# A change to a kernel

A Trainium2 kernel in raw Bass. Each change is traced through the code before it is run; then its result is given, and at the end why.

## The inputs

From the reference program:

~~~python
kernel_name = 'mk_xattn_ffn_d2_seqx_r4_6bf1f6'
~~~

The reference program's inputs, by name, type and shape:

~~~text
x: float32 [16, 128, 512]
ctx_2048: float32 [16, 128, 512]
L0_xattn_Wi: float32 [1536, 16]
L0_xattn_bi: float32 [16]
L0_xattn_Wf: float32 [1536, 16]
L0_xattn_bf: float32 [16]
L0_xattn_ln_scale: float32 [512]
L0_ffn_rms_weight: float32 [512]
L0_ffn_router_w: float32 [512, 8]
L0_ffn_w_gate: float32 [8, 512, 256]
L0_ffn_w_up: float32 [8, 512, 256]
L0_ffn_w_down: float32 [8, 256, 512]
L0_ffn_sw_gate: float32 [512, 256]
L0_ffn_sw_up: float32 [512, 256]
L0_ffn_sw_down: float32 [256, 512]
L1_xattn_q_w: float32 [512, 2048]
L1_xattn_q_b: float32 [2048]
L1_xattn_k_w: float32 [512, 2048]
L1_xattn_k_b: float32 [2048]
L1_xattn_v_w: float32 [512, 2048]
L1_xattn_v_b: float32 [2048]
L1_xattn_ki_w: float32 [512, 2048]
L1_xattn_ki_b: float32 [2048]
L1_xattn_vi_w: float32 [512, 2048]
L1_xattn_vi_b: float32 [2048]
L1_xattn_o_w: float32 [2048, 512]
L1_xattn_o_b: float32 [512]
L1_xattn_nq_s: float32 [2048]
L1_xattn_nkt_s: float32 [2048]
L1_xattn_nki_s: float32 [2048]
L1_ffn_weight: float32 [512, 512]
L1_ffn_bias: float32 [512]
~~~

## The kernel

This version passes the check below. Parts that the changes do not touch are left out, as marked.

~~~python
from contextlib import ExitStack
import numpy as np
import concourse.bass as bass
from concourse import mybir
F32 = mybir.dt.float32
F32R = mybir.dt.float32r
BF16 = mybir.dt.bfloat16
U32 = mybir.dt.uint32
ALU = mybir.AluOpType
ACT = mybir.ActivationFunctionType
AX = mybir.AxisListType.X
P = 128
B, S, D = 16, 128, 512
# ... lines 14 to 50 left out
class Phase:
# ... lines 52 to 71 left out
    def hold(self, eng, sem):
        eng.sem_inc(sem, 1)
# ... lines 74 to 77 left out
def three_passes(nc, out, lead_l, trail_l, lead_r, trail_r, first, last):
    nc.tensor.matmul(out, lead_l, lead_r, start=first, stop=False)
    nc.tensor.matmul(out, lead_l, trail_r, start=False, stop=False)
    return nc.tensor.matmul(out, trail_l, lead_r, start=False, stop=last)
class RowStats:
# ... lines 83 to 98 left out
    def root(self, act):
        act.wait_ge(self.aggregated, 1)
        self.nc.scalar.activation(self.K.rstd[:], self.K.mv[:, :, 1], ACT.Sqrt, bias=self.K.eps5[:, 0:1]
# ... lines 102 to 120 left out
def values_and_gates(nc, K, M, A, E1, x_split, lead, trail, keep, a, v_dram, tail_dram, split_dram, xn_dram, ct_dram, g_dram):
    with Phase(nc, "values") as ph:
# ... lines 123 to 146 left out
        bias = sb("bias", [64, 1])
# ... lines 148 to 162 left out
        product, even_done, odd_done = sem("product"), sem("even_done"), sem("odd_done")
# ... lines 164 to 174 left out
        ps = K.ps
# ... lines 176 to 178 left out
        def _(sp):
# ... lines 180 to 203 left out
            sp.dma_start(bias[0:H0, :], a["L0_xattn_bi"].rearrange("(h a) -> h a", a=1)).then_inc(gates_loaded, 16)
            sp.dma_start(bias[32:32 + H0, :], a["L0_xattn_bf"].rearrange("(h a) -> h a", a=1)).then_inc(gates_loaded, 16)
# ... lines 206 to 214 left out
            for u in range(UNITS):
# ... lines 216 to 233 left out
                if u in AHEAD_AT:
                    if u == AHEAD_AT[0]:
                        sp.wait_ge(x_product, (G - 1) * C + 1)
                        sp.wait_ge(split_stored, 2 * G * 16)
                        sp.wait_ge(product, OPENS[-2])
# ... lines 239 to 278 left out
        def _(pool):
            own = Own(pool, own_pool)
            nc.gpsimd.memset(w_gate[:], 0.0)
            nc.gpsimd.memset(bias[:], 0.0).then_inc(cleared, 1)
# ... lines 283 to 286 left out
            for q in range(1, QUADS):
                pool.wait_ge(raw_loaded, 16 * q)
                if q > 1:
                    pool.wait_ge(product, OPENS[q - 1])
# ... lines 291 to 302 left out
        def _(act):
            def turn_lead(t):
                g, c = divmod(t, C)
                act.wait_ge(turned, t + 1)
                nc.scalar.activation(lead[:, g, c], ps[:, bank(t), :], ACT.Copy).then_inc(lead_done, 1)
            def turn_plain(t):
                g, c = divmod(t, C)
# ... lines 310 to 315 left out
            def keep_even(u):
                room(act, u)
                act.wait_ge(product, u + 1)
# ... lines 319 to 334 left out
            for u in range(GB, UNITS):
# ... lines 336 to 347 left out
                for g in range(G):
# ... lines 349 to 360 left out
                    if at == 5:
# ... lines 362 to 375 left out
                        nc.scalar.activation(fa, fa, ACT.Ln, bias=1.0).then_inc(sp_done, 1)
# ... lines 377 to 389 left out
        def _(dve):
            own = Own(dve, own_dve)
            def turn_trail(t):
                g, c = divmod(t, C)
# ... lines 394 to 414 left out
            def open_gates(g):
# ... lines 416 to 418 left out
                nc.vector.scalar_tensor_tensor(irow[:], ps[0:32, 6, :], bias[0:32, :], part[0:32, :], ALU.add, ALU.add)
                nc.vector.scalar_tensor_tensor(part[32:64, :], ps[32:64, 6, :], bias[32:64, :], part[32:64, :], ALU.add,
# ... lines 421 to 438 left out
            def keep_odd(u):
                room(dve, u)
                dve.wait_ge(product, u + 1)
# ... lines 442 to 488 left out
        def _(pe):
            def turn(t):
                g, c = divmod(t, C)
# ... lines 492 to 500 left out
            def unit(u):
# ... lines 502 to 512 left out
                ins.then_inc(product, 1)
            def first_chunk(c):
                pe.wait_ge(trail_done, c + 1)
                pe.wait_ge(wt_done, c + 1)
                for u in range(GB):
# ... lines 518 to 520 left out
                    if c == C - 1:
                        ins.then_inc(product, 1)
# ... lines 523 to 591 left out
def heads_and_keys(nc, K, M, A, E1, tail_dram, tail_w, tail_v, ctx_dram, ln_scale, xn_dram, ct_dram, g_dram, split_dram, b_dram, k_dram, rk):
    PER = H0
# ... lines 594 to 601 left out
    with Phase(nc, "heads") as ph:
# ... lines 603 to 620 left out
        key = sb("key", [P, 2, N])
        ksq = sb("ksq", [P, 2, N])
        kbias = sb("kbias", [P, H1])
# ... lines 624 to 633 left out
        key_stored = [sem("key_stored0"), sem("key_stored1")]
        kbias_loaded = sem("kbias_loaded")
        product, key_done, ksq_done, total_done = sem("product"), sem("key_done"), sem("ksq_done"), sem("total_done")
# ... lines 637 to 639 left out
        held_act, held_pool, held_sp = sem("held_act"), sem("held_pool"), sem("held_sp")
        def after(g, n):
            if n < PER:
                return g, n
            return ((g + 1) % G if isinstance(g, int) else within(nc, (g + 1) & (G - 1), G - 1)), n - PER
        def half(g):
            return g % 2 if isinstance(g, int) else within(nc, g & 1, 1)
        def raw_heads(g):
            return hraw[:, bass.ds(half(g), 1)].rearrange("p a b h e -> p (a b h) e")
        def lagging(g, n, step):
            q, m = divmod(n, PER)
            if not isinstance(g, int) or 0 <= (g + q) * PER + m < UNITS:
                step(g + q, m)
        def keys_at(g, n, off, step, first):
            if first and n + off < PER:
                if n + off in OPENING:
                    step(g, OPENING.index(n + off))
            else:
                lagging(g, n + off - LAG, step)
        def unit_number(g, m):
            return g * PER + m
        def from_unit(g, m, least):
            return not isinstance(g, int) or unit_number(g, m) >= least
# ... lines 663 to 668 left out
        ps = K.ps
        @block.sync
        def _(sp):
# ... lines 672 to 681 left out
            sp.dma_start(kbias[:], b_dram.rearrange("(h p) -> p h", p=P), allow_slow_non_contiguous=True
                         ).then_inc(kbias_loaded, 16)
            sp.dma_start(lnb[:], ln_scale.partition_broadcast(P)).then_inc(loaded_w, 16)
            def next_raw(g, m):
                if m % 2:
                    sp.wait_ge(wt_done, unit_number(g, m) + 1)
                    ph.hold(sp, held_sp)
                    A.load_raw(sp, (m // 2 + 2) % (PER // 2))
            def body(g, first, last=False):
                for n in range(PER):
                    if n % 2 == 0:
                        k = n // 2
                        sp.wait_ge(dec_done, g * PER + n + 2)
                        ph.hold(sp, held_sp)
                        load_g(g if k < PAIRS - 4 else after(g, PER)[0], (k + 4) % PAIRS)
                    if n % 4 == 2:
                        c = n // 4
                        sp.wait_ge(qk, g * PER + n + 6)
                        ph.hold(sp, held_sp)
                        load_q(g if c == 0 else after(g, PER)[0], (c + 3) % C)
                        load_kT(after(g, PER)[0], (c + 1) % C) if c < C - 1 else None
                    if n == 0:
                        if first:
# ... lines 705 to 707 left out
                    if first and n == 1:
                        sp.wait_ge(ctx1_done, 1)
                    if first and 1 <= n <= GB:
# ... lines 711 to 715 left out
                    if n == LAG:
                        if not first:
                            sp.wait_ge(product, g * PER)
                            ph.hold(sp, held_sp)
                        sp.wait_ge(split_loaded, (g + 1) * 2 * C * 16)
                        ph.hold(sp, held_sp)
                    if n >= LAG and not last:
                        A.load_split(sp, after(g, PER)[0], n - LAG)
                    if n == LAG and last:
# ... lines 725 to 732 left out
                    keys_at(g, n, 1, next_raw, first)
# ... lines 734 to 739 left out
            for m in range(PER - LAG + 1, PER):
                if unit_number(G - 1, m) + 3 < UNITS:
# ... lines 742 to 761 left out
        def _(pool):
# ... lines 763 to 766 left out
            def mask(g, n):
                h = n % PER
                pool.wait_ge(g_ring[h // 2 % 4], (g * (PAIRS // 4) + n // 8 + 1) * 16)
                ph.hold(pool, held_pool)
# ... lines 771 to 783 left out
            def scale(g, b):
                if b == 0:
                    pool.wait_ge(fac_done, g + 1)
                    ph.hold(pool, held_pool)
# ... lines 788 to 791 left out
            def weigh(g, b):
                if b == 0:
                    pool.wait_ge(norm_done, FIRST + g + 1)
                    ph.hold(pool, held_pool)
# ... lines 796 to 799 left out
            def add(g, b):
                if b == 0:
                    pool.wait_ge(scale_done, g + 1)
                    ph.hold(pool, held_pool)
                xg = K.x[:, bass.ds(g * GB + b, 1), :].rearrange("p a d -> p (a d)")
                ins = nc.gpsimd.tensor_tensor(xg, xg, piece(sq, b).rearrange("p h e -> p (h e)"), ALU.add)
                if b == GB - 1:
                    ins.then_inc(res_done, 1)
            def body(g, first):
                for n in range(PER):
                    mask(g, n + AHEAD)
                    at = n - (9 if first else 5)
                    if g + 1 < G and 0 <= at < 3:
                        for b in ((0,), (1, 2), (3,))[at]:
                            value(g + 1, g + 1, b)
                    if not first:
                        for at, step in ((8, scale), (10, weigh), (12, add)):
                            if at <= n < at + 2:
                                step(g - 1, 2 * (n - at))
                                step(g - 1, 2 * (n - at) + 1)
            for n in range(2):
                mask(0, n)
            for b in range(GB):
                value(0, 0, b)
            for n in range(2, AHEAD):
                mask(0, n)
            pool.wait_ge(loaded_w, 16)
            body(0, True)
            for g in range(1, G):
                body(g, False)
            pool.wait_ge(E1.loaded, 48)
            pool.wait_ge(product, (G - 1) * PER)
            parts = [slice(k * 512, (k + 1) * 512) for k in range(2 * C * F // 512)]
            for k, cols in enumerate(parts):
                nc.gpsimd.tensor_scalar(E1.gate_up[0][:, cols], E1.raw[:, cols], 1.0, None, ALU.mult).then_inc(cut_lead, 1)
                if k:
                    prev = parts[k - 1]
                    pool.wait_ge(cut_lead, k)
                    nc.gpsimd.tensor_tensor(E1.gate_up[1][:, prev], E1.raw[:, prev], E1.gate_up[0][:, prev].bitcast(F32),
                                            ALU.subtract).then_inc(cut_trail, 1)
            pool.wait_ge(cut_lead, len(parts))
            nc.gpsimd.tensor_tensor(E1.gate_up[1][:, parts[-1]], E1.raw[:, parts[-1]],
                                    E1.gate_up[0][:, parts[-1]].bitcast(F32), ALU.subtract).then_inc(cut_trail, 1)
            pool.wait_ge(cut_trail, len(parts))
            Phase.clear_over(nc)
        @block.scalar
        def _(act):
            nc.scalar.activation(K.scrap[:], K.ones[:, 0:1], ACT.Exp)
            def exp(g, n, first):
                act.wait_ge(masked, g * PER + n + 1)
                if not (first and n < 2):
                    act.wait_ge(c_done, g * PER + n - 1)
                ph.hold(act, held_act)
                g1, h = after(g, n)
                for b in range(GB):
                    ins = nc.scalar.activation(dec[:, n % 2, b], gmax[:, h // 2 % 4, h % 2 * N + b * S:h % 2 * N + (b + 1) * S],
                                               ACT.Exp, scale=-1.0,
                                               bias=M.nat[:, 0, bass.ds(g1, 1), b, h:h + 1].rearrange("p a h -> p (a h)"))
                ins.then_inc(dec_done, 1)
            def quad(g, c):
                act.wait_ge(quad_turned, g * QUADS + c + 1)
                if c == 0 and g:
                    act.wait_ge(norm_done, FIRST + g - 1)
                nc.scalar.activation(hraw[:, half(g), :, 4 * c:4 * c + 4, :].rearrange("p b j e -> p b (j e)"),
                                     ps[:, 1, :].rearrange("p (b w) -> p b w", b=GB), ACT.Copy).then_inc(h_done, 1)
            def row_sums(g):
                act.wait_ge(h_done, (g + 1) * QUADS)
                nc.scalar.activation(small[:, 0], raw_heads(g)[:, :, LAST_E], ACT.Abs).then_inc(abs_done, 1)
            def square(g, part):
                if part == 0:
                    act.wait_ge(centred, g + 1)
                    act.wait_ge(res_done, FIRST + g)
                    ph.hold(act, held_act)
                rows = slice(part * 2 * H0, (part + 1) * 2 * H0)
                nc.scalar.activation(sq[:, rows], raw_heads(g)[:, rows, :], ACT.Square).then_inc(sq_done, 1)
            def deviation(g):
                act.wait_ge(var_done, g + 1)
                nc.scalar.activation(small[:, 4], small[:, 3], ACT.Sqrt, bias=K.eps6[:, 0:1]).then_inc(std_done, 1)
            def weight_lead(g, m):
                if from_unit(g, m, 2):
                    act.wait_ge(product, unit_number(g, m) - 1)
                ph.hold(act, held_act)
# ... lines 882 to 902 stand in the diff
                    if n % 4 == 0:
                        if n:
                            quad(g, n // 4 - 1)
                        elif not first:
                            quad(g - 1, QUADS - 1)
                    keys_at(g, n, 1, weight_lead, first)
                    exp(g, n + 2, first)
                    keys_at(g, n, -1, keep_key, first)
                    if not first:
                        if n == 1:
                            row_sums(g - 1)
                        if n == 4 or n == 5:
                            square(g - 1, n - 4)
                        if n == 7:
                            deviation(g - 1)
            exp(0, 0, True)
            exp(0, 1, True)
            body(0, True)
            for g in range(1, G):
                body(g, False)
            last = G - 1
            quad(last, QUADS - 1)
            row_sums(last)
            for m in range(PER - LAG, PER + 1):
                if m + 1 < PER:
                    weight_lead(last, m + 1)
                keep_key(last, m - 1)
                if m == PER - LAG + 3:
                    square(last, 0)
                    square(last, 1)
                if m == PER - LAG + 6:
                    deviation(last)
                    act.wait_ge(early_agg, 1)
                    nc.scalar.activation(K.rstd[:, 0:EARLY], K.mv[:, 0:EARLY, 1], ACT.Sqrt, bias=K.eps5[:, 0:1]
                                         ).then_inc(early_root, 1)
                if m == PER:
                    act.wait_ge(early_ms, 1)
                    nc.scalar.activation(msq[:], msq[:], ACT.Sqrt, bias=K.eps6[:, 0:1]).then_inc(early_rms, 1)
            def keep_tail(b):
                act.wait_ge(tail_product, b + 1)
                if b == 0:
                    act.wait_ge(wt_done, UNITS)
                nc.scalar.activation(tail_v[:, :, b, :], ps[:, TAIL_BANKS[b], :].rearrange("p (h e) -> p h e", h=4), ACT.Copy
                                     ).then_inc(tail_kept, 1)
            keep_tail(0)
            act.wait_ge(sums, 1)
            nc.scalar.activation(rk[:], ps[:, 2, 0:B], ACT.Sqrt, scale=1.0 / INNER, bias=K.eps6[:, 0:1]).then_inc(rk_done, 1)
            keep_tail(1)
            act.wait_ge(late_agg, 1)
            nc.scalar.activation(K.rstd[:, EARLY:], K.mv[:, EARLY:, 1], ACT.Sqrt, bias=K.eps5[:, 0:1]).then_inc(late_root, 1)
            for b in range(2, TAIL_IN_HEADS):
                keep_tail(b)
            act.wait_ge(late_root, 1)
            act.wait_ge(tail_kept, TAIL_IN_HEADS)
            for k in range(2):
                act.wait_ge(key_stored[k], 16 * (UNITS // 2))
        @block.vector
        def _(dve):
            own = Own(dve, own_dve)
            def decayed(g, n, first):
                dve.wait_ge(qk, g * PER + n // 4 * 4 + 4)
                dve.wait_ge(dec_done, g * PER + n + 1)
                if not (first and n < RING):
                    dve.wait_ge(pv, g * QUADS + n // 4)
                nc.vector.scalar_tensor_tensor(cmat[:, n % RING].rearrange("p b s -> p (b s)"), ps[:, 2 + n % 4, :],
                                               DH0 ** -0.5, dec[:, n % 2].rearrange("p b s -> p (b s)"),
                                               ALU.mult, ALU.mult).then_inc(c_done, 1)
            def divisor(g):
                dve.wait_ge(abs_done, g + 1)
                own(nc.vector.tensor_tensor(small[:, 1], small[:, 0],
                                            M.nat[:, 1, bass.ds(g, 1)].rearrange("p a b h -> p (a b h)"), ALU.max))
                own(nc.vector.tensor_scalar(small[:, 1], small[:, 1], 1e-6, None, ALU.add))
                own(nc.vector.reciprocal(small[:, 1], small[:, 1]))
            def context_sum(g, b):
                if b == 0:
                    dve.wait_ge(loaded_ctx, (g + 1) * GB * 16)
                    if g:
                        dve.wait_ge(ctx1_done, g)
                nc.vector.tensor_reduce(piece(cmean, b), ctx[:, b, :].rearrange("p (h e) -> p h e", e=DH0), AX, ALU.add
                                        ).then_inc(csum_done, 1)
                if b == GB - 1:
                    dve.wait_ge(csum_done, (g + 1) * GB)
                    nc.vector.tensor_scalar(cmean[:], cmean[:], 1.0 / DH0, None, ALU.mult).then_inc(cmean_done, 1)
            def gather(g, c):
                dve.wait_ge(pv, g * QUADS + c + 1)
                if g or c:
                    dve.wait_ge(quad_turned, g * QUADS + c)
                nc.vector.tensor_copy(hT[:], ps[:, 0, :]).then_inc(ht_done, 1)
            def close(g, part):
                rows = slice(part * 2 * H0, (part + 1) * 2 * H0)
                ins = nc.vector.tensor_reduce(small[:, 2, rows], raw_heads(g)[:, rows, 0:LAST_E], AX, ALU.add)
                if part:
                    own(ins)
                    nc.vector.tensor_scalar(raw_heads(g)[:, :, LAST_E], small[:, 2], -1.0, None, ALU.mult).then_inc(centred, 1)
            def variance(g, part):
                dve.wait_ge(sq_done, 2 * g + part + 1)
                rows = slice(part * 2 * H0, (part + 1) * 2 * H0)
                ins = nc.vector.tensor_reduce(small[:, 3, rows], sq[:, rows], AX, ALU.add)
                if part:
                    own(ins)
                    own(nc.vector.scalar_tensor_tensor(small[:, 3], small[:, 3], 1.0 / DH0, small[:, 1], ALU.mult, ALU.mult))
                    nc.vector.tensor_tensor(small[:, 3], small[:, 3], small[:, 1], ALU.mult).then_inc(var_done, 1)
            def factor(g):
                dve.wait_ge(std_done, g + 1)
                own(nc.vector.reciprocal(small[:, 4], small[:, 4]))
# ... lines 1008 to 1013 stand in the diff
                if m == 0:
                    nc.vector.tensor_copy(t, ksq[:, 0, :]).then_inc(total_done, 1)
                else:
                    dve.wait_ge(total_done, unit_number(g, m))
                    nc.vector.tensor_tensor(t, t, ksq[:, m % 2, :], ALU.add).then_inc(total_done, 1)
            def body(g, first):
                for n in range(PER):
                    if n % 4 == 3:
                        gather(g, n // 4)
                    decayed(g, n + 1, first)
                    at = n - (7 if first else 3)
                    if g + 1 < G and at in (0, 1):
# ... lines 1026 to 1032 stand in the diff
                        if n == 1 or n == 2:
                            close(g - 1, n - 1)
                        if n == 5 or n == 6:
                            variance(g - 1, n - 5)
                        if n == 7:
                            factor(g - 1)
                        if n >= PER - GB // 2:
                            if n == PER - GB // 2:
                                dve.wait_ge(res_done, FIRST + g)
                            for b in range(2):
                                row_stats.batch((g - 1) * GB + 2 * (n - PER + GB // 2) + b)
            for b in range(GB):
                context_sum(0, b)
            decayed(0, 0, True)
            body(0, True)
            for g in range(1, G):
                body(g, False)
            last = G - 1
# ... lines 1051 to 1057 stand in the diff
            close(last, 1)
            for m in range(1, 4):
                finish(PER - LAG + m)
            dve.wait_ge(row_stats.summed, EARLY)
            for b in range(EARLY):
                ins = nc.vector.bn_aggr(K.mv[:, b, :], K.stats[:, b, :])
            ins.then_inc(early_agg, 1)
            finish(PER - LAG + 4)
            variance(last, 0)
            finish(PER - LAG + 5)
            variance(last, 1)
            finish(PER - LAG + 6)
            factor(last)
            dve.wait_ge(early_root, 1)
            early = slice(0, EARLY)
            own(nc.vector.reciprocal(K.rstd[:, early], K.rstd[:, early]))
            own(nc.vector.tensor_tensor(msq[:], K.mv[:, early, 1], K.rstd[:, early], ALU.mult))
            nc.vector.tensor_tensor(msq[:], msq[:], K.rstd[:, early], ALU.mult).then_inc(early_ms, 1)
            dve.wait_ge(fac_done, G)
            for b in range(GB):
                r = slice(b * H0, (b + 1) * H0)
                ins = nc.vector.tensor_tensor(sq[:, r, :], raw_heads(last)[:, r, :],
                                              small[:, 5, r].unsqueeze(2).broadcast_to([P, H0, DH0]), ALU.mult)
# ... lines 1081 to 1086 stand in the diff
            own(nc.vector.tensor_tensor(xg, xg, out, ALU.add))
            for b in range(last * GB, B):
                row_stats.batch(b)
            dve.wait_ge(early_rms, 1)
            own(nc.vector.reciprocal(msq[:], msq[:]))
            own(nc.vector.tensor_tensor(E1.scale[:, early], K.rstd[:, early], msq[:], ALU.mult))
            dve.wait_ge(row_stats.summed, B)
            for b in range(last * GB, B):
                ins = nc.vector.bn_aggr(K.mv[:, b, :], K.stats[:, b, :])
            ins.then_inc(late_agg, 1)
            dve.wait_ge(rk_done, 1)
            own(nc.vector.reciprocal(rk[:], rk[:]))
        @block.tensor
        def _(pe):
            def scores(g, n, first):
                c = n // 4
                pe.wait_ge(kT_ring[c % C], (g + c // C + 1) * 16)
                pe.wait_ge(q_ring[c % 2], (g * (C // 2) + c // 2 + 1) * 16)
                if not (first and n < 4):
                    pe.wait_ge(c_done, g * PER + n)
                for b in range(GB):
                    for j in range(4):
                        r, s = slice(32 * j, 32 * j + 32), slice(b * S, (b + 1) * S)
                        ins = nc.tensor.matmul(ps[:, 2 + j, s], kT[r, c % C, s], q[r, c % 2, s], start=True, stop=True)
                        if b == GB - 1:
                            ins.then_inc(qk, 1)
            def outputs(g, c):
                if c == 0:
                    pe.wait_ge(ctx1_done, g + 1)
                if g or c:
                    pe.wait_ge(ht_done, g * QUADS + c)
                pe.wait_ge(c_done, g * PER + 4 * c + 4)
                for b in range(GB):
                    for j in range(4):
                        ins = nc.tensor.matmul(ps[32 * j:32 * j + 32, 0, b * S:(b + 1) * S], ctx1[:, half(g), b, 4 * c + j, :],
                                               cmat[:, j, b, :], start=True, stop=True)
                ins.then_inc(pv, 1)
            def turn_heads(g, c):
                pe.wait_ge(ht_done, g * QUADS + c + 1)
                if g or c:
                    pe.wait_ge(h_done, g * QUADS + c)
                for b in range(GB):
                    ins = nc.tensor.transpose(ps[:, 1, b * P:(b + 1) * P], hT[:, b * S:(b + 1) * S], K.ident[:])
                ins.then_inc(quad_turned, 1)
            def keys(g, m):
                u = unit_number(g, m)
                if m == 0:
# ... lines 1134 to 1140 stand in the diff
                                       part(1, c), c == 0, c == C - 1)
                ins.then_inc(product, 1)
            def body(g, first):
                for n in range(PER):
                    keys_at(g, n, 0, keys, first)
                    if n % 4 == 2:
                        scores(g, n + 2, first)
                        outputs(g, n // 4)
                    if n % 4 == 3:
                        turn_heads(g, n // 4)
            scores(0, 0, True)
            body(0, True)
            for g in range(1, G):
                body(g, False)
            for m in range(PER - LAG, PER):
                keys(G - 1, m)
            pe.wait_ge(tail_loaded, 32)
            pe.wait_ge(h_done, G * QUADS)
            tail_unit(nc, ps, split, tail_w, 0).then_inc(tail_product, 1)
            pe.wait_ge(total_done, UNITS)
            for b in range(B):
                ins = nc.tensor.matmul(ps[:, 2, b:b + 1], total[:, b * S:(b + 1) * S], K.ones[:, 0:1],
                                       start=True, stop=True)
            ins.then_inc(sums, 1)
            for b in range(1, TAIL_IN_HEADS):
                tail_unit(nc, ps, split, tail_w, b).then_inc(tail_product, 1)
def mlstm(nc, K, E1, x_split, a, tail_dram, tail_w, tail_v, v_dram, split_dram, ct_dram, k_dram, rk):
    xn_dram = nc.dram_tensor("xn_turned", [C, P, T], F32).ap()
    g_dram = nc.dram_tensor("running_max", [H0 * T], F32).ap()
    with Phase(nc, "mlstm") as ph:
        M, A = Gates(), Ahead()
        M.nat = ph.sb("nat", [P, 2, G, GB, H0])
        A.ctx, A.kT = ph.sb("ctx", [P, GB, D]), ph.sb("kT", [P, C, N])
        A.q, A.gmax = ph.sb("q", [P, 2, N]), ph.sb("gmax", [P, 4, 2 * N])
        A.out = E1.raw[:, 0:4 * GB * DH1].rearrange("p (k b d) -> p k b d", k=4, b=GB)
        A.v_stored = ph.sem("v_stored")
        A.loaded_ctx = ph.sem("loaded_ctx")
        A.g_ring = [ph.sem(f"g_ring{k}") for k in range(4)]
        A.q_ring = [ph.sem(f"q_ring{k}") for k in range(2)]
        A.kT_ring = [ph.sem(f"kT_ring{c}") for c in range(C)]
        A.raw = nc.alloc_sbuf_tensor_at("key_raw", [P, 2, C, 2 * P], F32, offset=KEY_RAW)
        A.wl = nc.alloc_sbuf_tensor_at("key_lead", [P, 2, C, P], F32R, offset=KEY_SPLIT)
        A.wt = nc.alloc_sbuf_tensor_at("key_trail", [P, 2, C, P], F32R, offset=KEY_SPLIT + 2 * C * P * 4)
        A.raw_loaded = [ph.sem("raw_loaded0"), ph.sem("raw_loaded1")]
        A.split_loaded, A.wl_done, A.wt_done = ph.sem("split_loaded"), ph.sem("wl_done"), ph.sem("wt_done")
        def load_raw(sp, pair):
            sp.dma_start(A.raw[:, pair % 2], a["L1_xattn_ki_w"][:, pair * 2 * P:(pair + 1) * 2 * P].rearrange(
                "(c p) n -> p c n", p=P)).then_inc(A.raw_loaded[pair % 2], 16)
        def load_split(sp, g, part):
            k, c = divmod(part, C)
            half = g % 2 if isinstance(g, int) else within(nc, g & 1, 1)
            sp.dma_start(E1.split[:, bass.ds(half, 1), k, c].rearrange("p a n -> p (a n)").bitcast(F32),
                         split_dram[k, c, :, bass.ds(g * N, N)]).then_inc(A.split_loaded, 16)
        def weight_lead(act, m, loads):
            act.wait_ge(A.raw_loaded[m // 2 % 2], (loads + 1) * 16)
            nc.scalar.activation(A.wl[:, m % 2], A.raw[:, m // 2 % 2, :, (m % 2) * P:(m % 2 + 1) * P], ACT.Copy
                                 ).then_inc(A.wl_done, 1)
        def weight_trail(dve, u):
            m = u % H1
            dve.wait_ge(A.wl_done, u + 1)
            nc.vector.tensor_tensor(A.wt[:, m % 2], A.raw[:, m // 2 % 2, :, (m % 2) * P:(m % 2 + 1) * P],
                                    A.wl[:, m % 2].bitcast(F32), ALU.subtract).then_inc(A.wt_done, 1)
        A.load_raw, A.load_split, A.weight_lead, A.weight_trail = load_raw, load_split, weight_lead, weight_trail
        with Phase(nc, "of_ctx") as sub:
            lead, keep, trail = sub.sb("lead", [P, G, C, N], F32R), sub.sb("keep", [32, GB, S]), sub.sb("trail", [P, G, C, N], F32R)
            values_and_gates(nc, K, M, A, E1, x_split, lead, trail, keep, a, v_dram, tail_dram, split_dram, xn_dram, ct_dram, g_dram)
        heads_and_keys(nc, K, M, A, E1, tail_dram, tail_w, tail_v, a["ctx_2048"], a["L0_xattn_ln_scale"], xn_dram, ct_dram, g_dram, split_dram,
                       a["L1_xattn_ki_b"], k_dram, rk)
def choose(nc, K, R, ph, block, bank, logits, meanwhile):
    sb, sem = ph.sb, ph.sem
    top = sb("top", [P, B, 8])
    idx = sb("idx", [P, B, 8], U32)
    pos = sb("pos", [P, B, 2])
    row = sb("row", [P, B])
    chosen = sb("chosen", [P, 2, B, E])
    both = sb("both", [P, B, E])
    number = sb("number", [P, B, E])
    tile_number = sb("tile_number", [P, TILES + 1, E])
    tile_size = sb("tile_size", [P, E, B])
    before = sb("before", [P, P])
# ... lines 1221 to 1327 left out
def turned_and_shared(nc, K, R, E1, tail_w, tail_v, v_dram, lead, trail, normal, logits, rows_dram, gate_up_dram, rk, rk_dram):
# ... lines 1329 to 1331 left out
    with Phase(nc, "shared") as ph:
# ... lines 1333 to 1354 left out
        ps = K.ps
# ... lines 1356 to 1389 left out
        def _(act):
            act.wait_ge(ms_done, 1)
            nc.scalar.activation(square[:], square[:], ACT.Sqrt, bias=K.eps6[:, 0:1]).then_inc(rms_done, 1)
            act.wait_ge(E1.small_loaded, 32)
            nc.scalar.activation(rw[:, :, 0, :], E1.rw[:], ACT.Copy).then_inc(rw_lead, 1)
            def turned_rows(g, at):
                for c in chunks(g)[at]:
                    bank = ps[:, 4 * (g % 2) + c, :]
                    act.wait_ge(turned, through(g, c))
                    nc.scalar.activation(lead[:, c, g * N:(g + 1) * N], bank, ACT.Identity, scale=E1.wcol[:, c:c + 1]
# ... lines 1400 to 1403 left out
            def keep_logits(g):
                act.wait_ge(tail_stored, 16)
                act.wait_ge(upright, g + 1)
                nc.scalar.activation(logits[:, g * GB:(g + 1) * GB, :],
                                     logit_bank(g)[:, 0:GB * E].rearrange("p (b e) -> p b e", b=GB),
                                     ACT.Identity).then_inc(logit_done, 1)
            first, rest = slice(0, 1), slice(1, C)
# ... lines 1411 to 1416 left out
            for g in range(2, G):
                keep_across(g - 2)
                turned_rows(g, first)
# ... lines 1420 to 1598 left out
def routed_experts(nc, K, R, E1, rows_dram, hid_dram, y_dram, weights, parked, parked_raw, ct_dram, v_w):
# ... lines 1600 to 1605 left out
    with Phase(nc, "routed") as ph:
# ... lines 1607 to 1639 left out
        held_act, held_sp = sem("held_act"), sem("held_sp")
# ... lines 1641 to 1644 left out
        ps = K.ps
# ... lines 1646 to 1652 left out
        def counts(t, least):
            return not isinstance(t[0], int) or number(t) >= least
# ... lines 1655 to 1672 left out
        def from_tile(t, least):
            return not isinstance(t[0], int) or tile_of(t) >= least
# ... lines 1675 to 1682 left out
        def _(sp):
            def load_rows(t):
                n = number(t)
                if counts(t, 2):
                    sp.wait_ge(turned, n - 1)
                    ph.hold(sp, held_sp)
# ... lines 1689 to 1695 left out
            def load_ring(t):
                n, m = tile_of(t), t[1] % DEEP
                if from_tile(t, DEEP):
                    sp.wait_ge(ht_done, n - DEEP + 1)
                    ph.hold(sp, held_sp)
# ... lines 1701 to 1703 left out
                ph.hold(sp, held_sp)
                sp.dma_start(ring[m], hid_dram[bass.ds(n, 1)].rearrange("n p f -> p (n f)")
                             ).then_inc(ring_loaded[m], 16)
            def store_y(t):
                n, m = tile_of(t), t[1]
                sp.wait_ge(y_done, n + 1)
                ph.hold(sp, held_sp)
# ... lines 1711 to 1721 left out
        def _(pool):
# ... lines 1723 to 1756 left out
            last = slice((G - 1) * N, G * N)
            parts = [[ct_dram[c, :, last] for c in range(C)]]
            parts += [[v_w[c * P:(c + 1) * P, q * N:(q + 1) * N] for c in range(C)] for q, _ in DEFERRED]
            for piece in range(PIECES):
                k, c = divmod(piece, C)
# ... lines 1762 to 1765 left out
        def _(act):
# ... lines 1767 to 1775 left out
            def lead_of(t):
# ... lines 1777 to 1780 left out
                ph.hold(act, held_act)
# ... lines 1782 to 1785 left out
            def silu(t):
# ... lines 1787 to 1790 left out
                ph.hold(act, held_act)
                nc.scalar.activation(gated[:, par, :], ps[:, 2 + par, 0:F], ACT.Silu).then_inc(silu_done, 1)
            def keep_hidden(t):
# ... lines 1794 to 1797 left out
                ph.hold(act, held_act)
                nc.scalar.activation(hidT[:, par], ps[:, 4 + par, 0:F], ACT.Copy).then_inc(hidT_done, 1)
            def store_hidden(t):
                n, par = number(t), t[1] % 2
                act.wait_ge(hidT_done, n + 1)
                ph.hold(act, held_act)
# ... lines 1804 to 1827 left out
            def hidden_lead(t):
# ... lines 1829 to 1832 left out
                ph.hold(act, held_act)
                nc.scalar.activation(hl[:, m % 2].rearrange("p f s -> p (f s)"), ring[m], ACT.Copy
                                     ).then_inc(hl_done, 1)
            def keep(t):
# ... lines 1837 to 1840 left out
                ph.hold(act, held_act)
                nc.scalar.activation(y[:, m, :], ps[:, (6 + m % 4) % 8, :], ACT.Copy).then_inc(y_done, 1)
            def second_slot(t):
# ... lines 1844 to 1846 left out
                if isinstance(t[0], int) and t == (0, 5):
# ... lines 1848 to 1859 left out
        def _(dve):
# ... lines 1861 to 1917 left out
            def parked_piece(piece, part):
                k, c = divmod(piece, C)
# ... lines 1920 to 2011 left out
def queries(nc, K, R, A, L, parked, wo, q_ahead, prob, y_dram, w_dram, b_dram, q_dram, v_dram, rstd, tern_w, tern_dram):
# ... lines 2013 to 2017 left out
    with Phase(nc, "queries") as ph:
# ... lines 2019 to 2032 left out
        bias = sb("bias", [P, H1])
# ... lines 2034 to 2042 left out
        wl_done, wt_done, product, head_done, sq_done, total_done = (
            sem("wl_done"), sem("wt_done"), sem("product"), sem("head_done"), sem("sq_done"), sem("total_done"))
# ... lines 2045 to 2060 left out
        ps = K.ps
# ... lines 2062 to 2084 left out
        def _(sp):
# ... lines 2086 to 2090 left out
            sp.dma_start(bias[:], b_dram.rearrange("(h p) -> p h", p=P), allow_slow_non_contiguous=True).then_inc(bias_loaded, 16)
# ... lines 2092 to 2107 left out
            for u, (h, g) in enumerate(UNITS):
# ... lines 2109 to 2124 left out
                if u == 50:
# ... lines 2126 to 2129 left out
                    sp.wait_ge(product, LAST[5] + 1)
# ... lines 2131 to 2141 left out
        def _(pool):
# ... lines 2143 to 2150 left out
            for p in range(EARLY, PAIRS):
                pool.wait_ge(raw_loaded[p % 2], 16 * (p // 2 + 1))
                pool.wait_ge(product, LAST[p - EARLY] + 1)
# ... lines 2154 to 2158 left out
            for b in range(B):
                pool.wait_ge(product, BIASED + b)
# ... lines 2161 to 2164 left out
        def _(act):
# ... lines 2166 to 2171 left out
            def root(g):
                act.wait_ge(aggregated, g + 1)
                nc.scalar.activation(K.rstd[:, g * GB:(g + 1) * GB], K.mv[:, g * GB:(g + 1) * GB, 1], ACT.Sqrt,
                                     bias=K.eps5[:, 0:1]).then_inc(rooted, 1)
            def turn_lead(t):
                g, c = divmod(t, C)
# ... lines 2178 to 2200 left out
            for u, (h, g) in enumerate(UNITS):
                act.wait_ge(product, u + 1)
                if u >= HEADS_RING:
                    act.wait_ge(q_stored[u % HEADS_RING], 16 * (u // HEADS_RING))
                nc.scalar.activation(head[:, u % HEADS_RING, :], ps[:, u % 4, :], ACT.Identity, bias=bias[:, h:h + 1]
# ... lines 2206 to 2208 left out
                nc.scalar.activation(sq[:, u % 2, :], ps[:, u % 4, :], ACT.Square, bias=bias[:, h:h + 1]
# ... lines 2210 to 2224 left out
                if u == ROOTED:
                    act.wait_ge(sums, 1)
                    nc.scalar.activation(rstd[:, 0:GB], ps[:, 6, 0:GB], ACT.Sqrt, scale=1.0 / INNER, bias=K.eps6[:, 0:1]
                                         ).then_inc(std_done, 1)
                    nc.scalar.activation(K.scrap[:], K.ones[:, 0:1], ACT.Exp)
                if u in EXPS:
                    j = EXPS[u]
                    act.wait_ge(max_done, j + 1)
                    act.wait_ge(product, LAST[5] + 1)
                    for b in range(GB):
                        ins = nc.scalar.activation(prob[:, j, b, :], ps[:, 4 + j, b * S:(b + 1) * S], ACT.Exp,
                                                   bias=row[:, j, 1, b:b + 1], scale=rstd[:, b:b + 1],
# ... lines 2237 to 2240 left out
        def _(dve):
# ... lines 2242 to 2276 left out
            def turn_trail(t):
                g, c = divmod(t, C)
# ... lines 2279 to 2281 left out
            def add_square(u):
                h, g = UNITS[u]
                t = total[:, g * N:(g + 1) * N]
                dve.wait_ge(sq_done, u + 1)
                if h == 0:
                    nc.vector.tensor_copy(t, sq[:, u % 2, :]).then_inc(total_done, 1)
                else:
                    dve.wait_ge(total_done, max(v for v in range(u) if UNITS[v][1] == g) + 1)
                    nc.vector.tensor_tensor(t, t, sq[:, u % 2, :], ALU.add).then_inc(total_done, 1)
# ... lines 2291 to 2299 left out
            for u in range(len(UNITS)):
                g, k = divmod(u, FIRST_HEADS)
# ... lines 2302 to 2304 left out
                add_square(u)
# ... lines 2306 to 2364 left out
        def _(pe):
            def turn(t):
                g, c = divmod(t, C)
# ... lines 2368 to 2395 left out
            for u, (h, g) in enumerate(UNITS):
# ... lines 2397 to 2408 left out
                ins.then_inc(product, 1)
# ... lines 2410 to 2452 left out
def attend_and_last(nc, K, A, L, wo, q_ahead, prob, q_dram, k_dram, v_dram, rq, rk_dram, tern_dram, out):
# ... lines 2454 to 2456 left out
    with Phase(nc, "attend") as ph:
# ... lines 2458 to 2486 left out
        own_dve, row_done, held_sp, held_act = sem("own_dve"), sem("row_done"), sem("held_sp"), sem("held_act")
        def group(it):
            return it >> 2 if isinstance(it, int) else within(nc, it >> 2, G - 1)
        def quad_of(it):
            return it & 3 if isinstance(it, int) else within(nc, it & 3, QUADS - 1)
        def half(g):
            return g % 2 if isinstance(g, int) else within(nc, g & 1, 1)
# ... lines 2494 to 2501 left out
        def ahead(it, par, j, d, step):
            q, k = divmod(j + d, 4)
            if not isinstance(it, int) or 0 <= it + q < IT:
# ... lines 2505 to 2509 left out
        tern_loaded, staged, rows_turned, lead_done, trail_done, product, y_done, stored = (
            sem("tern_loaded"), sem("staged"), sem("rows_turned"), sem("lead_done"), sem("trail_done"),
            sem("product"), sem("y_done"), sem("stored"))
        early, late = slice(0, EARLY), slice(EARLY, B)
        block = ph.block()
        ps = K.ps
        @block.sync
        def _(sp):
# ... lines 2518 to 2533 left out
            def loads(it):
                for j in range(4):
                    sp.wait_ge(kn_done, (it - 1) * 4 + j + 1)
                    ph.hold(sp, held_sp)
                    load_k(it, j)
                    i, m = (it, j - 1) if j else (it - 1, 3)
                    if not (isinstance(i, int) and i == 0):
                        sp.wait_ge(scores, (i - 1) * 4 + m + 1)
                        ph.hold(sp, held_sp)
                        load_q(i, m)
                    i, m = (it, 0) if j == 3 else (it - 1, j + 1)
                    if not (isinstance(i, int) and i == 0):
                        sp.wait_ge(mixed, (i - 1) * 4 + m + 1)
                        ph.hold(sp, held_sp)
# ... lines 2548 to 2593 left out
        def _(act):
# ... lines 2595 to 2597 left out
            def softmax(it, j):
                n, g = it * 4 + j, group(it)
                act.wait_ge(max_done, n + 1)
                ph.hold(act, held_act)
                for b in range(GB):
                    ins = nc.scalar.activation(prob[:, j % 2, b, :], ps[:, j % 2, b * S:(b + 1) * S], ACT.Exp,
                                               bias=row[:, j % 2, 1, b:b + 1], scale=rq[:, bass.ds(g * GB + b, 1)],
# ... lines 2605 to 2609 left out
            def head(it, par, j):
                act.wait_ge(mixed, it * 4 + j + 1)
                ph.hold(act, held_act)
                nc.scalar.activation(ol[:, par, j, :], ps[:, 4 + j % 2, :], ACT.Identity,
                                     bias=vbias[:, bass.ds(quad_of(it) * 4 + j, 1)]).then_inc(ol_done, 1)
            def weight_lead(i):
                nc.scalar.activation(wol[:, i], raw[:, i], ACT.Copy).then_inc(wol_done, 1)
            def body(it, par):
                for j in range(4):
                    if not (isinstance(it, int) and it * 4 + j == 0):
# ... lines 2620 to 2622 left out
                    if isinstance(it, int) and it == 1:
# ... lines 2624 to 2630 left out
            nc.scalar.activation(K.rstd[:, early], K.mv[:, early, 1], ACT.Sqrt, bias=K.eps5[:, 0:1]).then_inc(early_root, 1)
# ... lines 2632 to 2634 left out
            for b in range(EARLY):
                nc.scalar.activation(L.normal[:, b, :], K.x[:, b, :], ACT.Identity, scale=K.rstd[:, b:b + 1],
                                     bias=L.shift[:, b:b + 1]).then_inc(normal_done, 1)
# ... lines 2638 to 2643 left out
            nc.scalar.activation(K.rstd[:, late], K.mv[:, late, 1], ACT.Sqrt, bias=K.eps5[:, 0:1]).then_inc(late_root, 1)
# ... lines 2645 to 2647 left out
        def _(dve):
            for first in (acc_done, ot_done,):
                dve.sem_inc(first, FIRST)
# ... lines 2651 to 2655 left out
            def keys(it, j):
                if not (isinstance(it, int) and it == 0):
                    dve.wait_ge(k_ring[j], it * 16)
                if j == 0 and not (isinstance(it, int) and it < QUADS):
# ... lines 2660 to 2688 left out
            def body(it, par):
                for j in range(4):
# ... lines 2691 to 2695 left out
                    if isinstance(it, int) and it == 1 and j == 3:
# ... lines 2697 to 2699 left out
                    if isinstance(it, int) and it >= IT - 2:
# ... lines 2701 to 2728 left out
            def finish(g):
                for b in range(g * GB, (g + 1) * GB):
                    dve.wait_ge(product, b + 1)
# ... lines 2732 to 2757 left out
        def _(pe):
            pe.sem_inc(final, FIRST)
            pe.sem_inc(scores, OPENED)
            def n_before(it, j):
                return not isinstance(it, int) or it * 4 + j >= 2
            def score(it, j):
                if not (isinstance(it, int) and it == 0):
# ... lines 2765 to 2779 left out
            def mix(it, j):
                pe.wait_ge(probT_done, FIRST + it * 4 + j + 1)
                if not (isinstance(it, int) and it == 0):
# ... lines 2783 to 2789 left out
            def output(it, par, b):
                if isinstance(it, int) and it == 0 and b == 0:
# ... lines 2792 to 2795 left out
                if not isinstance(it, int) or it * GB + b >= 2:
# ... lines 2797 to 2828 left out
            def products(g):
                pe.wait_ge(trail_done, (g + 1) * C)
                for b in range(g * GB, (g + 1) * GB):
# ... lines 2832 to 2840 left out
                    ins.then_inc(product, 1)
# ... lines 2842 to 2859 left out
def two_layers(nc, a, out):
# ... lines 2861 to 2880 left out
    with ExitStack() as stack:
# ... lines 2882 to 2888 left out
        K.ps = stack.enter_context(nc.psum_tensor("banks", [P, 8, 512], F32))
# ... lines 2890 to 2906 left out
        L = LastWeights()
# ... lines 2908 to 2936 left out
~~~

## The check

Each version is built for the chip and then run in the instruction-level simulator with its race detector on. The run must end, and the outputs must be finite and agree with the reference within bounds. A version can fail by a data race, a semaphore race, a deadlock, NaN or inf, wrong values, a read of memory that it has not written, or a refusal by the build. The simulator fills memory that was never written with NaN and refuses most reads of bytes that still belong to an earlier tile.

## Change 1, to the kernel above

~~~diff
--- before.py
+++ after.py
@@ -882,21 +882,10 @@
                 A.weight_lead(act, m, g * (PER // 4) + m // 4)
             def keep_key(g, m):
                 u = unit_number(g, m)
-                if isinstance(g, int) and u == 0:
-                    act.wait_ge(kbias_loaded, 16)
-                act.wait_ge(product, u + 1)
-                if from_unit(g, m, 2):
-                    act.wait_ge(key_stored[m % 2], (g * (PER // 2) + m // 2) * 16)
-                ph.hold(act, held_act)
-                nc.scalar.activation(key[:, m % 2, :], ps[:, 6 + m % 2, :], ACT.Identity, bias=kbias[:, m:m + 1]
-                                     ).then_inc(key_done, 1)
-                if from_unit(g, m, 2):
+                act.wait_ge(key_done, u + 1)
+                if u >= 2:
                     act.wait_ge(total_done, u - 1)
-                ph.hold(act, held_act)
-                nc.scalar.activation(ksq[:, m % 2, :], ps[:, 6 + m % 2, :], ACT.Square, bias=kbias[:, m:m + 1]
-                                     ).then_inc(ksq_done, 1)
-                act.wait_ge(key_done, u + 1)
-                ph.hold(act, held_act)
+                nc.scalar.activation(ksq[:, m % 2, :], key[:, m % 2, :], ACT.Square).then_inc(ksq_done, 1)
                 act.dma_start(k_dram[m, :, bass.ds(g * N, N)], key[:, m % 2, :]).then_inc(key_stored[m % 2], 16)
             def body(g, first):
                 for n in range(PER):
@@ -1008,6 +997,17 @@
                 nc.vector.tensor_tensor(small[:, 5], small[:, 4], small[:, 1], ALU.mult).then_inc(fac_done, 1)
             def weight_trail(g, m):
                 A.weight_trail(dve, unit_number(g, m))
+            def bias_key(g, m):
+                u = unit_number(g, m)
+                if u == 0:
+                    dve.wait_ge(kbias_loaded, 16)
+                dve.wait_ge(product, u + 1)
+                if u >= 2:
+                    dve.wait_ge(key_stored[m % 2], (u // 2) * 16)
+                nc.vector.tensor_scalar(key[:, m % 2, :], ps[:, 6 + m % 2, :], kbias[:, m:m + 1], None, ALU.add
+                                        ).then_inc(key_done, 1)
+                if u:
+                    add_square(*divmod(u - 1, PER))
             def add_square(g, m):
                 dve.wait_ge(ksq_done, unit_number(g, m) + 1)
                 t = total[:, bass.ds(g * N, N)]
@@ -1026,7 +1026,7 @@
                         context_sum(g + 1, 2 * at)
                         context_sum(g + 1, 2 * at + 1)
                     keys_at(g, n, 1, weight_trail, first)
-                    keys_at(g, n, -1, add_square, first)
+                    keys_at(g, n, -1, bias_key, first)
                     if not first:
                         if n == 1:
                             divisor(g - 1)
@@ -1051,7 +1051,7 @@
             def finish(m):
                 if m + 1 < PER:
                     weight_trail(last, m + 1)
-                add_square(last, m - 1)
+                bias_key(last, m - 1)
             finish(PER - LAG)
             divisor(last)
             close(last, 0)
@@ -1081,6 +1081,7 @@
             own(ins)
             finish(PER - 1)
             finish(PER)
+            add_square(last, PER - 1)
             out = sq[:].rearrange("p (b h) e -> p b (h e)", b=GB)
             own(nc.vector.tensor_tensor(out, out, lnb[:].unsqueeze(1).broadcast_to([P, GB, D]), ALU.mult))
             xg = K.x[:, last * GB:, :]
@@ -1134,7 +1135,7 @@
                     pe.wait_ge(split_loaded, (g + 1) * 2 * C * 16)
                 pe.wait_ge(wt_done, u + 1)
                 if from_unit(g, m, 2):
-                    pe.wait_ge(ksq_done, u - 1)
+                    pe.wait_ge(key_done, u - 1)
                 part = lambda k, c: split[:, bass.ds(half(g), 1), k, c, :].rearrange("p a n -> p (a n)")
                 for c in range(C):
                     ins = three_passes(nc, ps[:, 6 + m % 2, :], wl[:, m % 2, c, :], wt[:, m % 2, c, :], part(0, c),
~~~

### Trace

1. Hunks in order.
 - ACT `keep_key`: loses the waits on `kbias_loaded`, `product`, `key_stored`, the bank read into `key` and three holds. It waits for `key_done` and `total_done`, squares from `key`, then stores.
 - DVE gains `bias_key`: waits on `kbias_loaded`, `product`, `key_stored`; reads PSUM bank 6 + m%2 and `kbias`; writes `key`; increments `key_done`; then calls `add_square` for unit u-1.
 - Body and `finish` call `bias_key`; one `add_square(last, PER - 1)` is added after `finish(PER)`.
 - PE `keys` waits for `key_done` u-1 in place of `ksq_done` u-1.

2. Constants. `finish` is called at PER-LAG to PER-LAG+6, then PER-1 and PER. Every unit needs one call, so LAG = 8. T-blocks of four heads and 512 columns are consistent with PER = 16, G = 4, 64 units. PER is even, so m%2 equals u%2.

3. Operand legality. `tensor_scalar(key..., ps[:, 6 + m % 2, :], kbias[:, m:m + 1], None, ALU.add)` has one PSUM tensor input of 512 fp32 (one bank), one fp32 [P,1] scalar and an SBUF output. All start at partition 0. The Trainium skill's PSUM page lets VectorE read PSUM and limits it to one PSUM tensor input, so this form is allowed. `kbias` is written by the SP DMA, whose 16 is awaited by DVE at u = 0, and later units follow on the same queue.

4. Is the PSUM bank safe? PE writes unit u into bank 6 + u%2 after `key_done` >= u-1, which means `bias_key` finished units 0..u-2. The last reader of that bank was `bias_key(u-2)`. ACT formerly read it through Square, but now reads `key`. For u = 2: `key_done` >= 1, unit 0 read. For u = 63: `key_done` >= 62, unit 61 read. In the other direction `dve.wait_ge(product, u + 1)` covers the matmuls. No overlap remains.

5. Is `key[:, u%2]` overwritten too early? It has two readers, the store and ACT's Square of unit u-2. The store: `(u // 2) * 16`; at u = 2 this is 16 (unit 0), at u = 17 it is 128 on semaphore 1 (units 1, 3, ..., 15), at u = 63 it is 496, thirty-one stores. Store u on that semaphore cannot be issued before `key_done` u+1, so its partial increments cannot fill the count.
 The Square has no wait of its own in `bias_key(u)`. But `bias_key(u-1)` ended with `add_square` of u-2, which waits for `ksq_done` >= u-1, the completion of Square(u-2). DVE had to pass that before reaching `bias_key(u)`. At u = 2: `bias_key(1)` waits for `ksq_done` >= 1. That closes it, group boundaries included, since `divmod(u - 1, PER)` at u = 16 gives (0, 15).

6. Is `ksq` safe? Square(u) overwrites the bytes of unit u-2 and waits for `total_done` >= u-1, after adds 0..u-2. The read by `add_square(u-1)` waits for `ksq_done` >= u. Adds are still in order: m = 0 copies, the others wait for `total_done` u. The extra call gives unit 63, so `total_done` reaches 64 for `pe.wait_ge(total_done, UNITS)`.

7. Does the store read finished data? `act.wait_ge(key_done, u + 1)` precedes both the Square and the `dma_start` on ACT. The value to be stored is DVE's completed write, signalled by the instruction's own increment; ACT no longer produces it. The removed holds increment `held_act`, which no printed line awaits. `quad` already uses two waits directly before an activation with no hold. The Trainium skill does not say that such an increment is needed.

8. Deadlock in the steady body. New edge: ACT `keep_key(u)` at slot n waits for DVE `bias_key(u)` at slot n.
 - Before it, DVE slot n needs `dec_done` for n+1 (exp issued in ACT slot n-1), `wl_done` from `weight_lead` (before `keep_key` in ACT slot n), and `product` for u, from PE slot n-1.
 - PE slot n-1 `keys(u)` needs `wt_done` from DVE slot n-2 or earlier and `key_done` u-1 from DVE slot n-2.
 - `add_square(u-1)` needs ACT Square(u-1), slot n-1.
 - PE `outputs` at slot 4c+2 needs `decayed(4c+3)`, done in DVE slot 4c+2 before `bias_key`. The gather at 4c+3 needs that `pv` only.
 Each edge points to earlier work.

9. DVE waits after or before `bias_key` that ACT now inherits.
 - Slot 1: `divisor` follows `bias_key`; ACT `row_sums` follows `keep_key`. No loop. Slots 5 and 7 have the same shape.
 - Slot 12: DVE waits for `res_done` from Pool's slots 12 and 13. ACT may then stand at slot 13's `keep_key`, with exp up to n = 15 issued. SP's refill at slot 12 needs `dec_done` of 14 in the group: available.
 - Slot 3: `context_sum(g+1)` waits for `loaded_ctx` before `bias_key`. ACT stands at slot 3 with exp 5 issued, so SP still passes slot 4's wait for `dec_done` 6. Its slot 5 or 6 would need later DVE or ACT work in the old version too. Some of these SP lines are left out.

10. First group. `keys_at` uses `OPENING` with the same offset -1 for ACT and DVE, so units come in identical order. At n = 0 the offset gives -1, which is no opening slot. First `context_sum(1, ...)` at slot 7 needs SP slots 1..4, where `dec_done` 6 is exp 5, ACT slot 3. Reachable.

11. Tail. ACT m = 11 runs `keep_key(10)`, needing DVE `finish(11)`, the last before the early aggregate. ACT m = 14 runs `weight_lead(15)`, `keep_key(13)`, `deviation`, early root. DVE `finish(14)` gives `bias_key(13)` and then `factor` waits for `std_done`: ACT gets there because `variance(last, 1)` came before `finish(14)`. DVE then signals `early_ms`. `finish(15)` and `finish(16)` give keys 14 and 15. ACT m = 16 squares unit 15 before it waits for `early_ms`, so the final `add_square` is met. PE `keys(15)` needs `key_done` for unit 13 and `wt_done` from `finish(14)`: both earlier.

12. Does anything depend on the moved semaphores elsewhere? `key_done` and `ksq_done` each have a single incrementing engine, DVE and ACT. ACT still waits for both `key_stored` totals of 16 * 32 at the end. Values equal the old ones: (bank + bias) then its square.

13. Weighing: no fault was found. The riskiest new access is DVE's overwrite of `key[:, m % 2, :]` against ACT's Square of unit u-2; the `ksq_done` wait in the previous `bias_key`'s `add_square` closes it. Residual risk lies in the dropped holds and the unseen SP and Pool lines. The forecast is a pass.

Verdict before the run: it passes the check (chance of passing: 87 in 100).

### Result

The version passed the check. It also gave the right result on a Trainium2 chip.

## Why change 1 passed

A near version failed with a data race:

~~~text
PsumBankConflict: PSUM bank conflict (core 0): DVE READ(banks) and the earlier Activation READ(banks) both use PSUM bank 6, partitions 0-31, and nothing orders them: the earlier instruction is Activation instruction #161 and engine DVE is only synchronized with Activation instructions through #156.
Prior Instruction I-2752 : ACT Activation out=[dt.float32@heads_ksq_set:[[1024, 128], [1, 512]]] in=[dt.float32@banks_set+3072:[[4096, 128], [1, 512]], dt.float32@heads_kbias_set:[[16, 128], [1, 1]], 1, 0] func=ActivationFunctionType.Square  update:S[heads_ksq_done]++1
[cut]
~~~

From that version to this one (the hunks that bear on the fault; 2 others are left out):

~~~diff
--- before.py
+++ after.py
@@ -883,14 +883,8 @@
             def keep_key(g, m):
                 u = unit_number(g, m)
-                if isinstance(g, int) and u == 0:
-                    act.wait_ge(kbias_loaded, 16)
-                act.wait_ge(product, u + 1)
-                if from_unit(g, m, 2):
+                act.wait_ge(key_done, u + 1)
+                if u >= 2:
                     act.wait_ge(total_done, u - 1)
-                ph.hold(act, held_act)
-                nc.scalar.activation(ksq[:, m % 2, :], ps[:, 6 + m % 2, :], ACT.Square, bias=kbias[:, m:m + 1]
-                                     ).then_inc(ksq_done, 1)
-                act.wait_ge(key_done, u + 1)
-                ph.hold(act, held_act)
+                nc.scalar.activation(ksq[:, m % 2, :], key[:, m % 2, :], ACT.Square).then_inc(ksq_done, 1)
                 act.dma_start(k_dram[m, :, bass.ds(g * N, N)], key[:, m % 2, :]).then_inc(key_stored[m % 2], 16)
             def body(g, first):
@@ -1010,9 +1004,10 @@
                 dve.wait_ge(product, u + 1)
                 if u >= 2:
-                    dve.wait_ge(key_stored[m % 2], (g * (PER // 2) + m // 2) * 16)
+                    dve.wait_ge(key_stored[m % 2], (u // 2) * 16)
                 nc.vector.tensor_scalar(key[:, m % 2, :], ps[:, 6 + m % 2, :], kbias[:, m:m + 1], None, ALU.add
                                         ).then_inc(key_done, 1)
+                if u:
+                    add_square(*divmod(u - 1, PER))
             def add_square(g, m):
-                bias_key(g, m)
                 dve.wait_ge(ksq_done, unit_number(g, m) + 1)
                 t = total[:, bass.ds(g * N, N)]
@@ -1032,5 +1027,5 @@
                         context_sum(g + 1, 2 * at + 1)
                     keys_at(g, n, 1, weight_trail, first)
-                    keys_at(g, n, -1, add_square, first)
+                    keys_at(g, n, -1, bias_key, first)
                     if not first:
                         if n == 1:
@@ -1140,5 +1136,4 @@
                 pe.wait_ge(wt_done, u + 1)
                 if from_unit(g, m, 2):
-                    pe.wait_ge(ksq_done, u - 1)
                     pe.wait_ge(key_done, u - 1)
                 part = lambda k, c: split[:, bass.ds(half(g), 1), k, c, :].rearrange("p a n -> p (a n)")
~~~

The delicate place is PSUM bank `6 + m % 2`, now read by VectorE in `bias_key`. In the kernel before the change, both reads of that bank were in `keep_key` on ScalarE, so one engine did them in turn. Now ScalarE waits with `act.wait_ge(key_done, u + 1)` and squares `key[:, m % 2, :]` in SBUF, so `keep_key` no longer reads the bank. TensorE reuses the bank only after `pe.wait_ge(key_done, u - 1)`, when the read of unit u-2 is complete.

The near version kept the Square on `ps[:, 6 + m % 2, :]` with `bias=kbias[:, m:m + 1]`, behind waits on `product`, `total_done` and, at unit 0, `kbias_loaded`. Its `bias_key` read the same bank after `product` and `key_stored`. Nothing ordered the two reads of one unit. The message names ScalarE's Square #161 reading bank 6 and a VectorE read synchronized only through #156. It does not print the VectorE instruction, but the only VectorE read of bank 6 or 7 in the printed code of this phase is the `tensor_scalar` in `bias_key`. The one for unit u+2 waits for a `product` that TensorE makes only after `ksq_done` of unit u, so the colliding read is that of the same unit.

The deciding rule comes from the message and the Trainium skill's PSUM page: reads by two engines in one bank and quadrant also collide, and on the chip raise an error and return mostly wrong data. The near version on a chip: not run.

For `key`, `add_square` of unit u-1 inside `bias_key(u)` puts the `ksq_done` wait ahead of the next overwrite.

The trace in hindsight. The forecast was right. Step 4 decided it: the Square "now reads `key`", leaving VectorE the only reader of the key products in the bank. It did not spell out that two reads can collide, and step 13 ranked the `key` overwrite as riskier.

Step 9 is false in "Slot 12: DVE waits for `res_done`". The line is `if n == PER - GB // 2`, which is 16 - 2 = 14, and it stands after `bias_key`. ScalarE can therefore pass slot 14's `keep_key` and stand at slot 15's with exp 17 issued, not "slot 13's `keep_key`, with exp up to n = 15". Pool's adds at slots 12 and 13 still come first, so no cycle follows.

Step 8 says that the gather needs "that `pv` only". It also waits for `quad_turned` of the quad before, which TensorE makes four slots earlier, so its conclusion stands.

Step 10 guesses at the unprinted `OPENING`, and step 9 leans partly on omitted SP lines. The result settles those deadlock doubts and the dropped holds.

To carry over. When a read of a PSUM bank moves from ScalarE to VectorE, list every other access to that bank and quadrant by another engine, TensorE's writes included; then, for example, order them with a semaphore or, as here, have the second reader take the SBUF copy after its completion wait.
